# A change to a kernel

A Trainium2 kernel in raw Bass. Each change is traced through the code before it is run; then its result is given, and at the end why.

## The inputs

From the reference program:

~~~python
kernel_name = 'mk_seq_postln_d1_jaxref_r4_386a6e'
_drawn_inputs = setup_inputs
def setup_inputs(seed: int=0):
    np.random.seed(seed)
    _w = jnp.asarray
    def _L0_attn_setup():
        import jax, jax.numpy as jnp
        import numpy as np
        B, N, D = (2, 1024, 512)
        H, DH, W = (8, 128, 128)
        SCALE = 8.0
        def _l2norm(t):
            return t / jnp.maximum(jnp.linalg.norm(t, axis=-1, keepdims=True), 1e-12)
        key = jax.random.key(seed)
        ks = jax.random.split(key, 5)
        return {'x': jax.random.normal(ks[0], (B, N, D), jnp.float32), 'Wq': jax.random.normal(ks[1], (H * DH, D), jnp.float32) * 0.02, 'Wkv': jax.random.normal(ks[2], (2 * H * DH, D), jnp.float32) * 0.02, 'q_scale': jnp.ones((DH,), jnp.float32), 'k_scale': jnp.ones((DH,), jnp.float32), 'Wg': jax.random.normal(ks[3], (H, D), jnp.float32) * 0.02, 'bg': jnp.zeros((H,), jnp.float32), 'Wo': jax.random.normal(ks[4], (D, H * DH), jnp.float32) * 0.02}
    _L0_attn_in = _L0_attn_setup()
    def _L0_ffn_setup():
        import jax, jax.numpy as jnp
        import numpy as np
        B, S, DIM = (2, 512, 512)
        INTER = 256
        E = 8
        K = 2
        N_SHARED = 1
        ROUTE_SCALE = 1.0
        key = jax.random.key(seed)
        ks = jax.random.split(key, 8)
        s_in = 1.0 / np.sqrt(DIM)
        s_hid = 1.0 / np.sqrt(INTER)
        return {'x': jax.random.normal(ks[0], (B, S, DIM), dtype=jnp.float32), 'gate_w': jax.random.normal(ks[1], (E, DIM), dtype=jnp.float32) * s_in, 'w1': jax.random.normal(ks[2], (E, INTER, DIM), dtype=jnp.float32) * s_in, 'w2': jax.random.normal(ks[3], (E, DIM, INTER), dtype=jnp.float32) * s_hid, 'w3': jax.random.normal(ks[4], (E, INTER, DIM), dtype=jnp.float32) * s_in, 'ws1': jax.random.normal(ks[5], (N_SHARED * INTER, DIM), dtype=jnp.float32) * s_in, 'ws2': jax.random.normal(ks[6], (DIM, N_SHARED * INTER), dtype=jnp.float32) * s_hid, 'ws3': jax.random.normal(ks[7], (N_SHARED * INTER, DIM), dtype=jnp.float32) * s_in}
    _L0_ffn_in = _L0_ffn_setup()
    _d = {'L0_attn_x': _L0_attn_in['x'], 'L0_attn_Wq': _L0_attn_in['Wq'], 'L0_attn_Wkv': _L0_attn_in['Wkv'], 'L0_attn_q_scale': _L0_attn_in['q_scale'], 'L0_attn_k_scale': _L0_attn_in['k_scale'], 'L0_attn_Wg': _L0_attn_in['Wg'], 'L0_attn_bg': _L0_attn_in['bg'], 'L0_attn_Wo': _L0_attn_in['Wo'], 'L0_ffn_gate_w': _L0_ffn_in['gate_w'], 'L0_ffn_w1': _L0_ffn_in['w1'], 'L0_ffn_w2': _L0_ffn_in['w2'], 'L0_ffn_w3': _L0_ffn_in['w3'], 'L0_ffn_ws1': _L0_ffn_in['ws1'], 'L0_ffn_ws2': _L0_ffn_in['ws2'], 'L0_ffn_ws3': _L0_ffn_in['ws3']}
    _x0 = _d['L0_attn_x']
    _d['L0_attn_x'] = jax.random.normal(jax.random.fold_in(jax.random.key(seed), 1), (4, 1024, 512), dtype=_x0.dtype)
    del _x0
    return _d
def setup_inputs(seed=0):
    import zlib
    import numpy as np
    out = dict(_drawn_inputs(seed))
    spreads = {'L0_attn_q_scale': (1.0, 0.6), 'L0_attn_k_scale': (1.0, 0.6), 'L0_attn_bg': (0.0, 0.8)}
    factors = {'L0_attn_Wq': 2.705, 'L0_attn_Wg': 5.837}
    for name, (base, spread) in spreads.items():
        noise = np.random.default_rng([zlib.crc32(name.encode()), seed]).standard_normal(out[name].shape)
        drawn = base * np.exp(spread * noise) if base else spread * noise
        out[name] = jnp.asarray(drawn.astype(out[name].dtype))
    for name, factor in factors.items():
        out[name] = (out[name] * factor).astype(out[name].dtype)
    return out
~~~

## The kernel

This version passes the check below. Parts that the changes do not touch are left out, as marked.

~~~python
from contextlib import ExitStack
import concourse.bass as bass
from concourse import mybir
ALU = mybir.AluOpType
ACT = mybir.ActivationFunctionType
F32 = mybir.dt.float32
F32R = mybir.dt.float32r
BF16 = mybir.dt.bfloat16
U32 = mybir.dt.uint32
I32 = mybir.dt.int32
AX_X = mybir.AxisListType.X
P = 128
D = 512
# ... lines 14 to 16 left out
NT = T // P
BLOCKS = 8
E = 8
I = 256
IC = I // P
EPS = 1e-5
BIG = 1e38
GRP = 512
HPG = GRP // P
NX = (2 * T + E * (P - 1)) // P
# ... lines 27 to 31 left out
NQ = NX + NT
# ... lines 33 to 36 left out
def block_kernel(nc, x, xT, wqkvT, woT, wo, wgT, bg, qs, ks, gateT, w13T, w2T, out):
    x2_d = nc.dram_tensor("x2_d", [T, D], F32, kind="Internal").ap()
    slot_d = nc.dram_tensor("slot_d", [SLOTS, 2], F32, kind="Internal").ap()
    eo_d = nc.dram_tensor("eo_d", [2 * T + 4 * P, D], F32, kind="Internal").ap()
    zero_d = nc.dram_tensor("zero_d", [P, D], F32, kind="Internal").ap()
    with ExitStack() as ctx:
        def sem(name):
            return ctx.enter_context(nc.semaphore(name))
        def sbuf(stack, name, shape, dt=F32):
            return stack.enter_context(nc.sbuf_tensor(name, shape, dt))
        bank = [ctx.enter_context(nc.psum_tensor(f"bank{i}", [P, GRP], F32)) for i in range(8)]
        psA, psS, psT, psO, psY = bank[0:2], bank[2:4], bank[4:6], bank[6], bank[7]
        ident = sbuf(ctx, "ident", [P, P])
        rstd = sbuf(ctx, "rstd", [P, 1])
        nhalf = sbuf(ctx, "nhalf", [P, HPG])
        bn6 = sbuf(ctx, "bn6", [P, 6])
# ... lines 53 to 136 left out
        ga = sbuf(s3, "ga", [P, 4, 2, D])
        gb = sbuf(s3, "gb", [P, 4, 2, D])
        oo = sbuf(s3, "oo", [P, 2, 2, D])
        mv2 = sbuf(s3, "mv2", [P, 2, 2, 2])
        rs2 = sbuf(s3, "rs2", [P, 2, 2])
# ... lines 142 to 256 left out
        w13_in = [sem(f"w13_in{i}") for i in range(E)]
        f_hi = sem("f_hi")
        f_lo = sem("f_lo")
        sh_lo = sem("sh_lo")
        sh2_in = sem("sh2_in")
        sh2_hi = sem("sh2_hi")
        sh2_lo = sem("sh2_lo")
        w2_in = [sem(f"w2_in{i}") for i in range(2)]
        w2_hi = sem("w2_hi")
        w2_lo = sem("w2_lo")
        gt_lo = sem("gt_lo")
        bx_in = [sem(f"bx_in{i}") for i in range(5)]
        bxg_in = [sem(f"bxg_in{i}") for i in range(4)]
        idxc_s = sem("idxc_s")
        dstc_s = sem("dstc_s")
        tx_s = sem("tx_s")
        bx_hi = sem("bx_hi")
        bx_lo = sem("bx_lo")
        h_s = sem("h_s")
        sil_s = sem("sil_s")
        g_s = sem("g_s")
        tg_s = sem("tg_s")
        gt_s = sem("gt_s")
        eo_s = sem("eo_s")
        res_s2 = sem("res_s2")
        wres_s = sem("wres_s")
        eo_out = [sem(f"eo_out{i}") for i in range(4)]
        exo_out = [sem(f"exo_out{i}") for i in range(4)]
        g_in = [sem(f"g_in{i}") for i in range(4)]
        zero_in = sem("zero_in")
        zero_out = sem("zero_out")
        gab_s = sem("gab_s")
        y_s = sem("y_s")
        fbn = sem("fbn")
        fmv = sem("fmv")
        fve = sem("fve")
        frs = sem("frs")
        fnm = sem("fnm")
        o_s = sem("o_s")
        o_out = [sem(f"o_out{i}") for i in range(2)]
        turns = {e.engine: sem(f"turns{n}") for n, e in enumerate((nc.sync, nc.gpsimd, nc.vector, nc.tensor))}
        block = ctx.enter_context(nc.Block())
        PROJ = ["q0", "k0", "q1", "k1", "v0", "v1", "v2"]
        QKV_COLS = {"q0": 0, "k0": H * P, "q1": GRP, "k1": H * P + GRP, "v0": 2 * H * P, "v1": 2 * H * P + GRP,
                    "v2": 2 * H * P + GRP + GRP // 2}
        QKV_WIDTH = {"v1": GRP // 2, "v2": GRP // 2 + H + E}
        PROJ_QK = ["q0", "k0", "q1", "k1"]
        W_LOADS = ["q0", "k0", "q1", "k1", "v0", "v1"]
        def projected(s, name):
            return 7 * s + PROJ.index(name) + 1
        NW = 8
        FIRST_BANK = {"q0": bank[0], "k0": bank[1], "q1": bank[2], "k1": bank[3], "v0": bank[4], "v1": bank[5], "v2": psY}
        def in_steps(eng, step):
            for s in range(3 * G):
                step(s, s % G, group=((s - 4) // G if s >= 4 else None))
            with eng.Fori(3, NG) as i:
                for j in range(G):
                    step(G * i + j, j, middle=True, group=i - 2)
        def routed(g, k):
            return 2 + RS * g + k
        def settled(eng):
            eng.sem_inc(turns[eng.engine], 1)
        def stages(s, middle):
            return (middle or s < NT), (middle or 1 <= s <= NT), (middle or s >= 2)
        def kind(q):
            return None if q < 0 or q >= NQ else "ex" if S1 <= q < S1 + NX else "sh"
        def row(q, q0):
            return q - S1 if kind(q0) == "ex" else q if q0 < S1 else q - NX
        def interior(q):
            return S1 + 4 <= q < S1 + NX - 4
        def taken(q, q0):
            return (res_s2 if kind(q0) == "sh" else wres_s), row(q, q0) + 1
        def stored(q, q0):
            return (eo_out if kind(q0) == "sh" else exo_out)[q0 % 4], 4 * (row(q, q0) - q0 % 4) + 16
        def result(q0):
            return eo[:, q0 % 4, :] if q0 % 4 < 2 else eo_b[:, q0 % 4 - 2, :]
        def place(q0):
            return (q0 + 2) % 4 if kind(q0) == "ex" else row(q0, q0) % 5
        def rows_of(q0):
            b = place(q0)
            return bx[:, b, :] if b < 4 else bx2[:, b - 4, :]
        def landed(q, q0):
            if kind(q0) == "ex":
                return bxg_in[place(q0)], 4 * (row(q, q0) - q0 % 4) + 16
            return bx_in[place(q0)], 16 * (row(q, q0) // 5 + 1)
        def place_free(q, q0):
            if kind(q0) == "ex" and q0 >= S1 + 4:
                return tx_s, q - 3
            before = max(p for p in range(q0) if place(p) == place(q0))
            return tx_s, before + 1
        def tile_steps(eng, step):
            for q in range(3, S1 + 8):
                step(q, q)
            with eng.Fori((S1 + 8) // 4, (S1 + NX - 4) // 4) as i:
                for k in range(4):
                    step(4 * i + k, S1 + 8 + k)
            for q in range(S1 + NX - 4, NQ + 1):
                step(q, q)
        PAIRS = NT // 2
        FIRST = S1 + NX
# ... lines 357 to 362 stand in the diff
        assert sorted(ORDER) == list(range(PAIRS))
        assert all(c < EARLY or at >= 2 * c + 2 - S1 for c, at in zip(ORDER, AT))
        AFTER = range(PAIRS, PAIRS + 2)
        def pair_at(q0):
            return AT.index(q0 - FIRST) if q0 - FIRST in AT else None
        def z_of(n):
            c = ORDER[n]
            return ga[:, n % 4, :, :] if c < EARLY else zs[:, 2 * c - S1:2 * c - S1 + 2, :]
        def lates(n):
            return sum(1 for c in ORDER[:n + 1] if c >= EARLY)
        @block.sync
        def _(sp):
            sp.dma_start(xt[:, 0, :, :], xT[:, 0:P].rearrange("(c p) n -> p c n", p=P)).then_inc(xt_in[0], 16)
            for n in range(6):
                c0 = [0, H * P, GRP, H * P + GRP, 2 * H * P, 2 * H * P + GRP][n]
                sp.dma_start(stage[n], wqkvT[:, c0:c0 + GRP].rearrange("(c p) n -> p c n", p=P)).then_inc(w_in[n], 16)
                if n == 3:
                    sp.dma_start(wo_n[:, :, :], wo.rearrange("(c p) k -> p c k", p=P)).then_inc(wo_n_in, 16)
            def weights(e):
                src = w13T[e, :, :].rearrange("(c p) n -> p c n", p=P)
                sp.dma_start(w13_f[e][:, :, :], src).then_inc(w13_in[e], 16)
            def load(q, q0):
                sp.dma_start(rows_of(q0), x2_d[row(q, q0) * P:(row(q, q0) + 1) * P, :]).then_inc(bx_in[place(q0)], 16)
            def store_rows(w, par):
                sp.wait_ge(x2_s, w + 1)
                settled(sp)
                for dst in (x2_d, eo_d):
                    sp.dma_start(dst[bass.ds(w * P, P), :], xr[:, par, 0:D]).then_inc(x2_out[par], 16)
                sp.dma_start(eo_d[bass.ds(w * P + T, P), :], zero_d).then_inc(zero_out, 16)
            def step(s, j, middle=False, group=None):
# ... lines 393 to 427 left out
            for q in range(3):
                load(q, q)
            weights(0)
            sp.wait_ge(sim_s, 4 * NT)
            sp.dma_start(sh2_raw[:, :, :], w2T[E, :, :].rearrange("(c p) n -> p c n", p=P)).then_inc(sh2_in, 16)
            load(3, 3)
            store_rows(NT - 2, 0)
            weights(1)
            weights(2)
            weights(3)
            store_rows(NT - 1, 1)
            sp.wait_ge(wo_s, 2 * NT)
            load(4, 4)
            def load_second(q, q0):
                b = q0 % 2
                if q0 >= S1 + 2:
                    sp.wait_ge(w2_lo, row(q, q0) - 1)
                    settled(sp)
                e = nc.values_load(expert_of[0:1, bass.ds(row(q, q0), 1)], engines=[mybir.EngineType.SP], min_val=0,
                                   max_val=E - 1, skip_runtime_bounds_check_because="it is a count cut off at E - 1")
                sp.dma_start(w2_raw[:, b, :, :],
                             w2T[bass.ds(e, 1), :, :].rearrange("a (c p) n -> p (a c) n", p=P)).then_inc(w2_in[b], 16)
            def load_pair(n):
                b, c = n % 4, ORDER[n]
                if n >= 4:
                    sp.wait_ge(o_s, 2 * (n - 4) + 2)
                for dst, src in ((ga, eo_d), (gb, eo_d[T:2 * T, :])):
                    sp.dma_start(dst[:, b, :, :],
                                 src[c * 2 * P:(c + 1) * 2 * P, :].rearrange("(t p) n -> p t n", p=P))\
                      .then_inc(g_in[b], 16)
            def store_pair(n):
                c = ORDER[n]
                for k in range(2):
                    sp.wait_ge(o_s, 2 * n + k + 1)
                    sp.dma_start(out[(2 * c + k) * P:(2 * c + k + 1) * P, :], oo[:, n % 2, k, :]).then_inc(o_out[n % 2], 16)
            def combine(n):
                if 2 <= n:
                    store_pair(n - 2)
                if n + 2 < PAIRS:
                    load_pair(n + 2)
            def step(q, q0):
                par = q0 % 2
                if q0 + 1 == S1:
                    sp.wait_ge(experts_s, 1)
                if kind(q0 + 1) == "ex":
                    load_second(q + 1, q0 + 1)
                for k in ((5, 6) if q0 == 3 else (q0 + 3,)):
                    if kind(k) == "sh":
                        sp.wait_ge(*place_free(k, k))
                        load(k, k)
                if 3 <= q0 < E - 1:
                    weights(q0 + 1)
                if q0 == FIRST + 2:
                    for i in range(4):
                        sp.wait_ge(exo_out[i], 16 * NX // 4)
                    sp.wait_ge(h_s, FIRST)
                    load_pair(0)
                    load_pair(1)
                if pair_at(q0) is not None:
                    combine(pair_at(q0))
            tile_steps(sp, step)
            for n in AFTER:
                combine(n)
            for q in o_out:
                sp.wait_ge(q, 16 * NT // 2)
        @block.gpsimd
        def _(pool):
            def split_x(s, par, first=False):
# ... lines 496 to 501 left out
                pool.tensor_tensor(xl[:, par, :, :], xt[:, par, :, :], xh[:, par, :, :].bitcast(F32), ALU.subtract)\
# ... lines 503 to 508 left out
            pool.memset(nhalf[:, :], -0.5).then_inc(consts, 1)
# ... lines 510 to 564 left out
            def next_ids(g):
                pool.wait_ge(scat, 32 * G * (g + 1))
                settled(pool)
                pool.tensor_scalar(rec[:, :, :, 0], rec[:, :, :, 0], float(G * P), None, ALU.add).then_inc(rec_id, 1)
            def power(n, first=False):
# ... lines 570 to 572 left out
                pool.tensor_tensor(rnorm[:, :], ssmax[:, :], nhalf[:, :], ALU.pow).then_inc(rn_s, 1)
            def normalise(u, g):
                pool.wait_ge(gs_s, 2 * u + g + 1)
                pool.wait_ge(exp_s, 2 * u + g + 1)
                pool.tensor_tensor(pp[:, g * HPG:(g + 1) * HPG, :], pp[:, g * HPG:(g + 1) * HPG, :],
                                   gs[:, g * HPG:(g + 1) * HPG].unsqueeze(2).to_broadcast([P, HPG, 2 * P]),
                                   ALU.mult).then_inc(pn_s, 1)
            def row_power(w):
                pool.wait_ge(ve_s, w + 1)
                pool.tensor_tensor(rstd[:, :], vareps[:, :], nhalf[:, 0:1], ALU.pow).then_inc(rstd_s, 1)
# ... lines 583 to 607 left out
            pool.tensor_tensor(sh13l[:, :, :], sh_raw[:, :, :], sh13h[:, :, :].bitcast(F32), ALU.subtract).then_inc(sh_lo, 1)
# ... lines 609 to 618 left out
                pool.wait_ge(scat, 16 * NSC)
                pool.indirect_dma_start(out=slot_t[0:NX, :], out_offset=None, in_=slot_d.rearrange("(r c) a -> r (c a)", c=P),
                                        in_offset=bass.IndirectOffsetOnAxis(blk_u[0:NX, 0:1], 0)).then_inc(tok_in, 16)
            def gather(q, q0):
                b = place(q0)
                pool.wait_ge(*place_free(q, q0))
                settled(pool)
                pool.tensor_copy(idxc[:, b, :], idx_u[:, bass.ds(row(q, q0), 1)]).then_inc(idxc_s, 1)
                pool.wait_ge(idxc_s, row(q, q0) + 1)
                settled(pool)
                pool.indirect_dma_start(out=bx[:, b, :], out_offset=None, in_=x2_d,
                                        in_offset=bass.IndirectOffsetOnAxis(idxc[:, b, :], 0)).then_inc(bxg_in[b], 16)
            def scatter_results(q, q0):
                if q0 >= S1 + 4:
                    pool.wait_ge(*stored(q - 4, q0 - 4))
                    settled(pool)
                pool.tensor_copy(dstc[:, q0 % 4, :], dst_u[:, bass.ds(row(q, q0), 1)]).then_inc(dstc_s, 1)
                pool.wait_ge(*taken(q, q0))
                settled(pool)
                pool.wait_ge(dstc_s, row(q, q0) + 1)
                settled(pool)
                if q0 == S1:
                    pool.wait_ge(zero_out, 16 * (NT + 4))
                    for i in eo_out:
                        pool.wait_ge(i, 16 * S1 // 4)
                pool.indirect_dma_start(out=eo_d, out_offset=bass.IndirectOffsetOnAxis(dstc[:, q0 % 4, :], 0),
                                        in_=result(q0), in_offset=None, compute_op=ALU.add).then_inc(exo_out[q0 % 4], 16)
            def z_store(k, k0):
                if k0 == 0:
                    for i in x2_out:
# ... lines 649 to 654 stand in the diff
                pool.tensor_tensor(ga[:, b, :, :], ga[:, b, :, :], gb[:, b, :, :], ALU.add).then_inc(gab_s, 1)
            def pair_power(n):
                b = n % 2
                pool.wait_ge(fmv, 2 * n + 2)
                if n >= 2:
                    pool.wait_ge(o_s, 2 * n - 2)
                pool.tensor_scalar(rs2[:, b, :], mv2[:, b, :, 1], EPS, None, ALU.add).then_inc(fve, 1)
                pool.tensor_scalar(nm2[:, b, :], mv2[:, b, :, 0], -1.0, None, ALU.mult).then_inc(fve, 1)
                pool.wait_ge(fve, 2 * n + 2)
                pool.tensor_tensor(rs2[:, b, :], rs2[:, b, :], nhalf[:, 0:2], ALU.pow).then_inc(frs, 1)
                pool.wait_ge(frs, n + 1)
                pool.tensor_tensor(nm2[:, b, :], nm2[:, b, :], rs2[:, b, :], ALU.mult).then_inc(fnm, 1)
            def step(q, q0):
                if kind(q0 + 3) == "ex":
                    if q0 + 3 == S1:
                        pool.wait_ge(idx_s, 1)
                        for i in x2_out:
                            pool.wait_ge(i, 32 * NT // 2)
                    gather(q + 3, q0 + 3)
                for k in ((0, 1) if q0 == 3 else (q0 - 2,)):
                    if k < S1:
                        z_store(k, k)
                if q0 == 6:
                    slot_table()
                if kind(q0 - 1) == "ex":
                    scatter_results(q - 1, q0 - 1)
                if q0 == FIRST + 2:
                    add_pair(0)
                if pair_at(q0) is not None:
# ... lines 684 to 690 stand in the diff
            act.dma_start(wgs[:, 0, :, :], wgT.rearrange("(c p) n -> p c n", p=P)).then_inc(wg_in, 16)
            act.dma_start(wgs[:, 1, :, :], gateT.rearrange("(c p) n -> p c n", p=P)).then_inc(wg_in, 16)
            act.dma_start(bgb[:, :], bg.partition_broadcast(P)).then_inc(small_in, 16)
            act.dma_start(qks[:, :], qs.rearrange("(p a) -> p a", a=1)).then_inc(small_in, 16)
            act.dma_start(ksc[:, :], ks.rearrange("(p a) -> p a", a=1)).then_inc(small_in, 16)
            def weight_high(n):
                if n < 6:
                    act.wait_ge(w_in[n], 16)
                    c0 = QKV_COLS[W_LOADS[n]]
                    act.activation(wh[:, :, c0:c0 + GRP], stage[n], ACT.Copy).then_inc(w_hi, 1)
                else:
                    c = slice((n - 6) * HPG, (n - 5) * HPG)
                    act.wait_ge(wo_in[n - 6], 16)
                    act.activation(woh[:, c, 0:D], wo_raw[:, c, 0:D], ACT.Copy).then_inc(w_hi, 1)
            weight_high(0)
            act.wait_ge(wg_in, 32)
            act.activation(wh[:, :, 3 * H * P:3 * H * P + H], wgs[:, 0, :, :], ACT.Copy)
            weight_high(1)
            weight_high(2)
            def weight_hi(e, chunks=slice(0, DC)):
                act.wait_ge(w13_in[e], 16)
                act.activation(w13h[:, e, chunks, :], w13_f[e][:, chunks, :], ACT.Copy).then_inc(f_hi, 1)
            def split_b(q, q0):
                par = q0 % 2
                act.wait_ge(tx_s, q + 1)
                if q0 >= 2:
                    act.wait_ge(h_s, q - 1)
                act.activation(bh[:, par, :, :], bank[par][:, :], ACT.Copy).then_inc(bx_hi, 1)
            def squares(s, j, n, first=False):
                act.wait_ge(proj, projected(s, PROJ_QK[j]))
# ... lines 721 to 824 left out
            def turned(q, q0):
                par = q0 % 2
                act.wait_ge(tg_s, q + 1)
                if q0 >= 2:
                    act.wait_ge(eo_s, q - 1)
                act.activation(gTh[:, par, :, :], bank[4 + par][:, 0:I], ACT.Copy).then_inc(gt_s, 1)
            def silu(q, q0):
# ... lines 832 to 835 left out
                act.activation(gg[:, par, :], bank[2 + par][:, 0:I], ACT.Silu).then_inc(sil_s, 1)
            def second_hi(q, q0):
                par = q0 % 2
                act.wait_ge(w2_in[par], 8 * (row(q, q0) - par) + 16)
                if q0 >= S1 + 2:
                    act.wait_ge(eo_s, q - 1)
                act.activation(w2h[:, par, :, :], w2_raw[:, par, :, :], ACT.Copy).then_inc(w2_hi, 1)
            def take_shared(q, q0):
                act.wait_ge(eo_s, q + 1)
# ... lines 845 to 847 left out
                act.activation(dst, bank[6 + q0 % 2][:, :], ACT.Copy).then_inc(res_s2, 1)
# ... lines 849 to 855 left out
            act.wait_ge(proj, 7 * NT)
            act.wait_ge(x_lo, NT + 1)
            act.activation(sh13h[:, :, :], sh_raw[:, :, :], ACT.Copy).then_inc(f_hi, 1)
            heads_T(u, 1, u % 2, True)
            route_exp(NG - 2)
            split_b(0, 0)
            exps(u, 0)
            split_b(1, 1)
            exps(u, 1)
            p_T(u, 0, False)
            o_high(u, 0, False)
            p_T(u, 1, False)
            o_high(u, 1, False)
            silu(0, 0)
            silu(1, 1)
            split_b(2, 2)
            shared_second()
            turned(0, 0)
            split_b(3, 3)
            turned(1, 1)
            silu(2, 2)
            route_exp(NG - 1)
            take_shared(0, 0)
            take_shared(1, 1)
            def normalise(n):
                act.wait_ge(fnm, n + 1)
                for k in range(2):
                    if n >= 2:
                        act.wait_ge(o_out[n % 2], 32 * (n // 2))
# ... lines 885 to 891 stand in the diff
                if q0 + 1 < NQ:
                    split_b(q + 1, q0 + 1)
                turned(q - 1, q0 - 1)
                if kind(q0) == "ex":
                    second_hi(q, q0)
                if 0 <= q0 - HIGH_AT < E:
                    weight_hi(q0 - HIGH_AT)
                if q0 < NQ:
                    silu(q, q0)
                if kind(q0 - 1) == "ex":
                    act.wait_ge(eo_s, q)
# ... lines 903 to 909 stand in the diff
            tile_steps(act, step)
            for n in AFTER:
                combine(n)
        @block.tensor
        def _(pe):
            def turn_tokens(q, q0):
                par = q0 % 2
                pe.wait_ge(*landed(q, q0))
                if q0 >= 2:
                    pe.wait_ge(bx_lo, q - 1)
                for c in range(DC):
                    mm = pe.transpose(bank[par][:, c * P:(c + 1) * P], rows_of(q0)[:, c * P:(c + 1) * P], ident[:, :])
                mm.then_inc(tx_s, 1)
            def expert_at(j):
                settled(pe)
                return nc.values_load(expert_of[0:1, bass.ds(j, 1)], engines=[mybir.EngineType.PE], min_val=0,
                                      max_val=E - 1, skip_runtime_bounds_check_because="it is a count cut off at E - 1")
            def hidden(q, q0, e=None, chunks=range(DC)):
                par = q0 % 2
                pe.wait_ge(bx_lo, q + 1)
                if q0 >= 2:
                    pe.wait_ge(g_s, q - 1)
                if q0 == 0:
                    pe.wait_ge(sh_lo, 1)
                if q0 == S1:
                    pe.wait_ge(f_lo, E)
                if kind(q0) == "ex":
                    hi, lo = (w[:, bass.ds(e, 1), :, :].rearrange("p a c n -> p (a c) n") for w in (w13h, w13l))
                else:
                    hi, lo = sh13h[:, :, :], sh13l[:, :, :]
                for c in chunks:
                    for k, (a, b) in enumerate(((bh, hi), (bh, lo), (bl, hi))):
                        mm = pe.matmul(bank[2 + par][:, :], a[:, par, c, :], b[:, c, :], start=(c == 0 and k == 0),
# ... lines 943 to 945 left out
            def turn_g(q, q0):
# ... lines 947 to 950 left out
                for m in range(IC):
                    mm = pe.transpose(bank[4 + par][:, m * P:(m + 1) * P], gg[:, par, m * P:(m + 1) * P], ident[:, :])
                mm.then_inc(tg_s, 1)
            def expert_out(q, q0):
# ... lines 955 to 960 left out
                if kind(q0) == "ex":
# ... lines 962 to 965 left out
                for m in range(IC):
                    for k, (a, b) in enumerate(((gTh, hi), (gTh, lo), (gTl, hi))):
                        mm = pe.matmul(bank[6 + par][:, :], a[:, par, m, :], b[:, m, :], start=(m == 0 and k == 0),
                                       stop=(m == IC - 1 and k == 2))
                mm.then_inc(eo_s, 1)
# ... lines 971 to 1175 left out
            def step(q, q0):
                if q0 == SLOT_Q:
# ... lines 1178 to 1180 left out
                    for n in range(2):
                        pe.transpose(bank[4 + q0 % 2][:, I + n * NX:I + (n + 1) * NX], rows[:, :, n], ident[0:NX, 0:NX])\
                          .then_inc(tok_turned, 1)
                if q0 + 1 < NQ:
# ... lines 1185 to 1187 left out
                e = expert_at(row(q, q0)) if kind(q0) == "ex" else None
                turn_g(q - 1, q0 - 1)
                if q0 < NQ:
                    hidden(q, q0, e)
                if q0 == 3:
                    pe.wait_ge(gt_lo, 2)
                    count_choices(NG - 1, bank[4 + q0 % 2][:, I:GRP])
# ... lines 1195 to 1197 left out
        def _(dve):
            dve.memset(vv[:, 1, :, :], 0.0).then_inc(kv_clear, 1)
            def weight_low(n):
# ... lines 1201 to 1206 left out
                dve.tensor_tensor(lo, raw, hi.bitcast(F32), ALU.subtract).then_inc(w_lo, 1)
            weight_low(0)
            dve.wait_ge(gate_sum, 1)
            dve.scalar_tensor_tensor(out=wgs[:, 1, :, :], in0=psO[:, 0:E].unsqueeze(1).to_broadcast([P, DC, E]),
                                     scalar=-1.0 / D, in1=wgs[:, 1, :, :], op0=ALU.mult, op1=ALU.add)\
# ... lines 1212 to 1215 left out
            dve.scalar_tensor_tensor(out=qks[:, :], in0=qks[:, :], scalar=-8.0, in1=ksc[:, :],
                                     op0=ALU.mult, op1=ALU.mult).then_inc(qks_s, 1)
            def weight_lo(e, half):
                c = slice(half * DC // 2, (half + 1) * DC // 2)
                dve.wait_ge(f_hi, e + 2)
                ins = dve.tensor_tensor(w13l[:, e, c, :], w13_f[e][:, c, :], w13h[:, e, c, :].bitcast(F32), ALU.subtract)
                if half == 1:
                    ins.then_inc(f_lo, 1)
            def split_b(q, q0):
                par = q0 % 2
                dve.wait_ge(bx_hi, q + 1)
                dve.tensor_tensor(bl[:, par, :, :].rearrange("p c n -> p (c n)"), bank[par][:, :],
                                  bh[:, par, :, :].rearrange("p c n -> p (c n)").bitcast(F32), ALU.subtract)\
                   .then_inc(bx_lo, 1)
            def sums(s, j, first=False):
# ... lines 1231 to 1234 left out
                dve.tensor_reduce(ssum[:, :], sq[:, :].rearrange("p (h d) -> p h d", d=P), AX_X, ALU.add)\
# ... lines 1236 to 1240 left out
            def scale(s, j, attn_on):
# ... lines 1242 to 1246 left out
                dve.tensor_tensor(qkn[:, j, :].rearrange("p (h d) -> p h d", d=P),
                                  b[:, :].rearrange("p (h d) -> p h d", d=P),
                                  rnorm[:, :].unsqueeze(2).to_broadcast([P, HPG, P]), ALU.mult).then_inc(scaled, 1)
            def heads_low(u, g, upar, first):
# ... lines 1251 to 1256 left out
                dve.scalar_tensor_tensor(out=qTl[:, heads, :].rearrange("p h d -> p (h d)"), in0=psT[0][:, :],
                                         scalar=qks[:, 0:1], in1=qTh[:, heads, :].rearrange("p h d -> p (h d)").bitcast(F32),
                                         op0=ALU.mult, op1=ALU.subtract).then_inc(trev, 1)
                dve.wait_ge(qk_hi, 4 * u + 2 * g + 2)
                dve.tensor_tensor(kTl[:, upar, heads, :].rearrange("p h d -> p (h d)"), psT[1][:, :],
                                  kTh[:, upar, heads, :].rearrange("p h d -> p (h d)").bitcast(F32), ALU.subtract)\
                   .then_inc(trev, 1)
            def mask_max(u, g, upar, first, banks=range(2)):
                for b in banks:
# ... lines 1266 to 1270 left out
                    for hh in range(2):
                        h = g * HPG + 2 * b + hh
                        dve.tensor_tensor_reduce(
                            pp[:, h, :], psS[b][:, hh * 2 * P:(hh + 1) * 2 * P],
                            mask[:, 1 - upar:3 - upar, :].rearrange("p k j -> p (k j)"), 1.0, 3e38, ALU.add, ALU.min,
                            neg_mx[:, h:h + 1]).then_inc(masked, 1)
            def gate_scale(u, g, first):
# ... lines 1278 to 1281 left out
                dve.scalar_tensor_tensor(out=gden[:, c], in0=ez[:, c], scalar=1.0, in1=esum[:, c],
                                         op0=ALU.add, op1=ALU.mult).then_inc(gden_s, 1)
# ... lines 1284 to 1287 left out
            def o_low(u, g):
                dve.wait_ge(o_hi, 2 * u + g + 1)
                dve.tensor_tensor(ol[:, g * HPG:(g + 1) * HPG, :].rearrange("p h d -> p (h d)"), psO[:, :],
                                  oh[:, g * HPG:(g + 1) * HPG, :].rearrange("p h d -> p (h d)").bitcast(F32),
                                  ALU.subtract).then_inc(o_lo, 1)
            def add_gate(s, par, first=False, early=False):
# ... lines 1294 to 1296 left out
                dve.tensor_tensor(zb[:, :], psY[:, GRP // 2:GRP // 2 + H], bgb[:, :], ALU.add)
# ... lines 1298 to 1300 left out
            def gate_low():
                dve.wait_ge(wg_split, 1)
                for n, cols in enumerate((slice(3 * H * P, 3 * H * P + H), slice(3 * H * P + H, NCOL))):
                    ins = dve.tensor_tensor(wl[:, :, cols], wgs[:, n, :, :], wh[:, :, cols].bitcast(F32), ALU.subtract)
# ... lines 1305 to 1320 left out
            def layernorm_stats(src, n, bn, m, v, prev):
                dve.bn_stats(bn6[:, :], src).then_inc(bn, 1)
                dve.wait_ge(bn, n + 1)
                settled(dve)
                dve.bn_aggr(mv[:, :], bn6[:, :]).then_inc(m, 1)
# ... lines 1326 to 1328 left out
                dve.tensor_scalar(vareps[:, :], mv[:, 1:2], EPS, None, ALU.add).then_inc(v, 1)
            def add_rows(w, par, half):
                if half == 0:
# ... lines 1332 to 1334 left out
                    dve.tensor_tensor(xr[:, par, D // 2:DG], psA[1][:, 0:DG - D // 2], xr[:, par, D // 2:DG], ALU.add)\
                       .then_inc(res_s, 1)
                else:
                    dve.wait_ge(wo_s, 2 * w + 2)
                    dve.tensor_tensor(xr[:, par, 0:D // 2], psY[:, 0:D // 2], xr[:, par, 0:D // 2], ALU.add)\
# ... lines 1340 to 1343 left out
            def finish_rows(w, par, t):
                dve.wait_ge(rstd_s, w + 1)
                dve.tensor_scalar(xr[:, par, :], xr[:, par, :], mv[:, 0:1], rstd[:, 0:1], ALU.subtract, ALU.mult)\
# ... lines 1347 to 1357 left out
            def route_shift(g, n):
                dve.wait_ge(lg_read, G * g + G)
                chained(dve.tensor_reduce(r_m[:, :], logits[:, :, :], AX_X, ALU.max), g - 1, n)
                chained(dve.tensor_tensor(shifted[:, :, :], logits[:, :, :], per_tile(r_m[:, :]), ALU.subtract), g - 1, n + 1)
            def route_choose(g, first=False, last=False):
# ... lines 1363 to 1368 left out
                chained(dve.tensor_reduce(r_m[:, :], scores_e[:, :, :], AX_X, ALU.add), g, 1)
                chained(dve.reciprocal(r_m[:, :], r_m[:, :]), g, 2)
                chained(dve.tensor_tensor(scores_e[:, :, :], scores_e[:, :, :], per_tile(r_m[:, :]), ALU.mult), g, 3)
                for k, (src, chosen) in enumerate(((scores_e, first_e), (left, second_e))):
# ... lines 1373 to 1375 left out
                    chained(dve.tensor_tensor(work[:, :, :], work[:, :, :], per_expert(rev[:, :]), ALU.mult), g, n + 2)
# ... lines 1377 to 1379 left out
                    if k == 0:
                        chained(dve.scalar_tensor_tensor(out=left[:, :, :], in0=chosen[:, :, :], scalar=-2.0,
                                                         in1=scores_e[:, :, :], op0=ALU.mult, op1=ALU.add), g, 9)
                chained(dve.tensor_tensor(both_e[:, :, :], first_e[:, :, :], second_e[:, :, :], ALU.add), g, 15)
            def route_rank(g, count, n):
                dve.wait_ge(counts, n)
                chained(dve.tensor_tensor(rank[:, :, :], count[:, 0:G * E].rearrange("p (t e) -> p t e", e=E),
                                          per_expert(carry[:, :]), ALU.add), g, 16)
                chained(dve.tensor_tensor(carry[:, :], count[:, G * E:G * E + E], carry[:, :], ALU.add), g, 17)
            def route_slots(g, n=20, dst=slot_u):
                for k, chosen in enumerate((first_e, second_e)):
                    chained(dve.tensor_tensor(work[:, :, :], rank[:, :, :], chosen[:, :, :], ALU.mult), g, n + 2 * k)
                    chained(dve.tensor_reduce(slot_w4[:, k, :], work[:, :, :], AX_X, ALU.add), g, n + 1 + 2 * k)
                chained(dve.tensor_copy(dst[:, :, :], slot_w4[:, :, :]), g, n + 4)
            def step(s, j, middle=False, group=None):
# ... lines 1395 to 1433 left out
                if u_first:
                    dve.wait_ge(wog_hi, 1)
                    dve.tensor_tensor(wol[:, :, D:DG], psO[:, 0:H * E].rearrange("p (h e) -> p h e", e=E),
                                      woh[:, :, D:DG].bitcast(F32), ALU.subtract).then_inc(wog_lo, 1)
# ... lines 1438 to 1450 left out
            def set_mask(s, i, first=False):
                if not first:
                    dve.wait_ge(masked, 8 * (s - 1))
                dve.tensor_scalar(mask[:, 2, :], mask[:, 0, :], flag[:, bass.ds(i, 1)], None, ALU.add)\
# ... lines 1455 to 1457 left out
            def gate_hidden(q, q0):
                par = q0 % 2
                dve.wait_ge(sil_s, q + 1)
                dve.tensor_tensor(gg[:, par, :], bank[2 + par][:, I:2 * I], gg[:, par, :], ALU.mult).then_inc(g_s, 1)
            def turned_low(q, q0):
# ... lines 1463 to 1466 left out
                if q0 >= 2:
                    dve.wait_ge(eo_s, q - 1)
                dve.tensor_tensor(gTl[:, par, :, :].rearrange("p c n -> p (c n)"), bank[4 + par][:, 0:I],
                                  gTh[:, par, :, :].rearrange("p c n -> p (c n)").bitcast(F32), ALU.subtract)\
                   .then_inc(gt_lo, 1)
            def second_low(q, q0):
                par = q0 % 2
                dve.wait_ge(w2_hi, row(q, q0) + 1)
                dve.tensor_tensor(w2l[:, par, :, :], w2_raw[:, par, :, :], w2h[:, par, :, :].bitcast(F32), ALU.subtract)\
# ... lines 1476 to 1496 left out
            dve.tensor_tensor(sh2l[:, :, :], sh2_raw[:, :, :], sh2h[:, :, :].bitcast(F32), ALU.subtract).then_inc(sh2_lo, 1)
# ... lines 1498 to 1514 left out
            def place_blocks():
                dve.wait_ge(b_const, 4)
                then(dve.tensor_tensor(small[:, 0, :], carry[:, :], e_base[:, :], ALU.subtract))
                then(dve.tensor_scalar(small_i[:, 0, :], small[:, 0, :], float(P - 1), None, ALU.add))
                then(dve.tensor_scalar(small_i[:, 1, :], small_i[:, 0, :], 7, None, ALU.arith_shift_right))
                then(dve.tensor_copy(small[:, 1, :], small_i[:, 1, :]))
                then(dve.tensor_tensor_scan(small[:, 2, :], ones_e[:, :], small[:, 1, :], 0.0, ALU.mult, ALU.add))
                then(dve.tensor_scalar(small[:, 3, :], small[:, 1, :], -1.0, float(T // P), ALU.mult, ALU.add))
                then(dve.tensor_scalar(small[:, 4, :], small[:, 2, :], jp[:, 0:1], None, ALU.is_le))
                then(dve.tensor_tensor(small[:, 5, :], small[:, 4, :], small[:, 3, :], ALU.mult))
                then(dve.tensor_reduce(blk_f[:, 0:1], small[:, 5, :], AX_X, ALU.add))
                then(dve.tensor_tensor(blk_f[:, 1:2], blk_f[:, 0:1], jp[:, 0:1], ALU.add))
                dve.tensor_copy(blk_u[:, 0:1], blk_f[:, 1:2]).then_inc(blk_s, 1)
            def place_experts():
                then(dve.tensor_tensor(jx[:, :, :], jx[:, :, :], small[:, 2, :].unsqueeze(1).to_broadcast([P, NX, E]),
                                       ALU.is_ge))
                then(dve.tensor_reduce(slot_f[:, 0, :], jx[:, :, :], AX_X, ALU.add))
                dve.tensor_scalar(expert_of[:, :], slot_f[:, 0, :], float(E - 1), None, ALU.min).then_inc(experts_s, 1)
            def slot_contents():
                b = bank[4 + SLOT_Q % 2]
                dve.wait_ge(experts_s, 1)
                dve.wait_ge(tok_turned, 2)
                then(dve.tensor_copy(slot_f[:, 0, :], b[:, I:I + NX]))
                then(dve.tensor_copy(slot_w[:, :], b[:, I + NX:I + 2 * NX]))
                then(dve.scalar_tensor_tensor(out=slot_f[:, 1, :], in0=slot_f[:, 0, :], scalar=float(2 * T),
                                              in1=jp128[:, :], op0=ALU.is_ge, op1=ALU.mult))
                then(dve.tensor_tensor(slot_f[:, 1, :], slot_f[:, 0, :], slot_f[:, 1, :], ALU.add))
                then(dve.tensor_copy(dst_u[:, :], slot_f[:, 1, :]))
                then(dve.tensor_scalar(slot_f[:, 1, :], slot_f[:, 0, :], float(T), float(T), ALU.is_ge, ALU.mult))
                then(dve.tensor_tensor(slot_f[:, 0, :], slot_f[:, 0, :], slot_f[:, 1, :], ALU.subtract))
                dve.tensor_scalar(idx_u[:, :], slot_f[:, 0, :], float(T - 1), None, ALU.min).then_inc(idx_s, 1)
            def total(n):
                b = n % 2
                z = z_of(n)
                dve.wait_ge(gab_s, n + 1)
                if ORDER[n] >= EARLY:
                    dve.wait_ge(res_s2, 2 * ORDER[n] + 2)
                    dve.tensor_tensor(z, z, ga[:, n % 4, :, :], ALU.add).then_inc(y_s, 1)
                    dve.wait_ge(y_s, lates(n))
                if n >= 2:
                    dve.wait_ge(fnm, n - 1)
                for k in range(2):
                    m = 2 * n + k
                    if m > 0:
                        dve.wait_ge(fmv, m)
# ... lines 1560 to 1567 stand in the diff
                    slot_contents()
                if q0 + 1 < NQ:
                    split_b(q + 1, q0 + 1)
                turned_low(q - 1, q0 - 1)
                if 0 <= q0 - LOW_AT < E:
                    weight_lo(q0 - LOW_AT, 0)
                if q0 == 3:
                    route_rank(NG - 1, bank[4 + q0 % 2][:, I:], NG)
                    route_slots(NG - 1, 18, slot_last)
                if q0 < NQ:
                    gate_hidden(q, q0)
                if q0 == 4:
                    place_blocks()
                if q0 == 5:
                    place_experts()
                if 0 <= q0 - LOW_AT < E:
                    weight_lo(q0 - LOW_AT, 1)
                if kind(q0) == "ex":
# ... lines 1586 to 1591 stand in the diff
_INS = ["x", "xT", "wqkvT", "woT", "wo", "wgT", "bg", "qs", "ks", "gateT", "w13T", "w2T"]
def kernel(**inputs):
    import numpy as _np
    import concourse.bacc as _bacc
    from concourse import mybir as _mybir
    from concourse.bass_utils import run_bass_kernel_spmd as _run
    a = {k: _np.asarray(v) for k, v in inputs.items()}
    x = a["L0_attn_x"].reshape(T, D)
    w13 = _np.concatenate([_np.concatenate([a["L0_ffn_w1"], a["L0_ffn_w3"]], axis=1),
                           _np.concatenate([a["L0_ffn_ws1"], a["L0_ffn_ws3"]], axis=0)[None]], axis=0)
    w2 = _np.concatenate([a["L0_ffn_w2"], a["L0_ffn_ws2"][None]], axis=0)
    laid = {
        "x": x,
        "xT": _np.pad(x.T, ((0, 0), (0, P))),
        "wqkvT": _np.concatenate([a["L0_attn_Wq"], a["L0_attn_Wkv"]], axis=0).T,
        "woT": a["L0_attn_Wo"].T,
        "wo": a["L0_attn_Wo"],
        "wgT": a["L0_attn_Wg"].T,
        "bg": a["L0_attn_bg"],
        "qs": a["L0_attn_q_scale"],
        "ks": a["L0_attn_k_scale"],
        "gateT": a["L0_ffn_gate_w"].T,
        "w13T": w13.transpose(0, 2, 1),
        "w2T": w2.transpose(0, 2, 1),
    }
    nc = _bacc.Bacc("TRN2", target_bir_lowering=False, num_devices=1, dynamic_dma_scratch_size=4096)
    arrays, args = {}, []
    for name in _INS:
        arr = _np.ascontiguousarray(laid[name])
        arrays[f"in_{name}"] = arr
        args.append(nc.dram_tensor(f"in_{name}", arr.shape, _mybir.dt.from_np(arr.dtype), kind="ExternalInput").ap())
    out = nc.dram_tensor("out_0", (T, D), F32, kind="ExternalOutput").ap()
# ... lines 1624 to 1626 left out
~~~

## The check

Each version is built for the chip and then run in the instruction-level simulator with its race detector on. The run must end, and the outputs must be finite and agree with the reference within bounds. A version can fail by a data race, a semaphore race, a deadlock, NaN or inf, wrong values, a read of memory that it has not written, or a refusal by the build. The simulator fills memory that was never written with NaN and refuses most reads of bytes that still belong to an earlier tile.

## Change 1, to the kernel above

~~~diff
--- before.py
+++ after.py
@@ -357,6 +357,7 @@
         SLOT_Q = S1 - 3
         LOW_AT = 4
         HIGH_AT = 3
+        LAST = PAIRS - 1
         EARLY = S1 // 2
         ORDER = [6, 0, 7, 1, 8, 9, 2, 10, 3, 11, 4, 12, 5, 13, 14, 15]
         AT = [3, 4, 5, 6, 7, 8, 10, 11, 12, 13, 14, 15, 16, 17, 18, 20]
@@ -649,6 +650,10 @@
                         pool.wait_ge(i, 32 * NT // 2)
                 pool.wait_ge(*taken(k, k0))
                 pool.dma_start(eo_d[k * P:(k + 1) * P, :], result(k0), accum_op=ALU.add).then_inc(eo_out[k0 % 4], 16)
+            def tile_power(k):
+                r = rs2[:, LAST % 2, k:k + 1]
+                pool.wait_ge(fve, 2 * LAST + k + 1)
+                pool.tensor_tensor(r, r, nhalf[:, 0:1], ALU.pow).then_inc(frs, 1)
             def add_pair(n):
                 b = n % 4
                 pool.wait_ge(g_in[b], 32 * (n // 4) + 32)
@@ -684,7 +689,10 @@
                     n = pair_at(q0)
                     if n + 1 < PAIRS:
                         add_pair(n + 1)
-                    pair_power(n)
+                    if n < LAST:
+                        pair_power(n)
+                if q0 >= NQ - 1:
+                    tile_power(q0 - NQ + 1)
             tile_steps(pool, step)
         @block.scalar
         def _(act):
@@ -885,7 +893,7 @@
                     act.activation(oo[:, n % 2, k, :], z_of(n)[:, k, :], ACT.Identity, bias=nm2[:, n % 2, k:k + 1],
                                    scale=rs2[:, n % 2, k:k + 1]).then_inc(o_s, 1)
             def combine(n):
-                if 1 <= n <= PAIRS:
+                if 1 <= n <= LAST:
                     normalise(n - 1)
             def step(q, q0):
                 par = q0 % 2
@@ -903,7 +911,7 @@
                     act.wait_ge(*stored(q - 5, q0 - 5))
                     act.activation(result(q0 - 1), bank[6 + 1 - par][:, :], ACT.Copy,
                                    scale=slot_w[:, bass.ds(row(q - 1, q0 - 1), 1)]).then_inc(wres_s, 1)
-                if kind(q0 - 1) == "sh":
+                if kind(q0 - 1) == "sh" and q0 - 1 < NQ - 2:
                     take_shared(q - 1, q0 - 1)
                 if pair_at(q0) is not None:
                     combine(pair_at(q0))
@@ -1560,8 +1568,28 @@
                     dve.bn_stats(bn6[:, :], z[:, k, :]).then_inc(fbn, 1)
                     dve.wait_ge(fbn, m + 1)
                     dve.bn_aggr(mv2[:, b, k, :], bn6[:, :]).then_inc(fmv, 1)
+            def finish_tile(k):
+                z, b = z_of(LAST)[:, k, :], LAST % 2
+                dve.wait_ge(gab_s, LAST + 1)
+                dve.wait_ge(eo_s, NQ - 1 + k)
+                dve.tensor_tensor(z, bank[6 + (NQ + k) % 2][:, :], ga[:, LAST % 4, k, :], ALU.add).then_inc(y_s, 1)
+                dve.wait_ge(y_s, lates(LAST) + k)
+                if k == 0:
+                    dve.wait_ge(fnm, LAST - 1)
+                m = 2 * LAST + k
+                dve.wait_ge(fmv, m)
+                dve.bn_stats(bn6[:, :], z).then_inc(fbn, 1)
+                dve.wait_ge(fbn, m + 1)
+                dve.bn_aggr(mv2[:, b, k, :], bn6[:, :]).then_inc(fmv, 1)
+                dve.wait_ge(fmv, m + 1)
+                dve.tensor_scalar(rs2[:, b, k:k + 1], mv2[:, b, k, 1:2], EPS, None, ALU.add).then_inc(fve, 1)
+                dve.wait_ge(frs, LAST + 1 + k)
+                if k == 0:
+                    dve.wait_ge(o_out[b], 32 * (LAST // 2))
+                dve.tensor_scalar(oo[:, b, k, :], z, mv2[:, b, k, 0:1], rs2[:, b, k:k + 1], ALU.subtract, ALU.mult)\
+                   .then_inc(o_s, 1)
             def combine(n):
-                if n < PAIRS:
+                if n < LAST:
                     total(n)
             def step(q, q0):
                 if q0 == SLOT_Q:
@@ -1586,6 +1614,8 @@
                     second_low(q, q0)
                 if pair_at(q0) is not None:
                     combine(pair_at(q0))
+                if q0 >= NQ - 1:
+                    finish_tile(q0 - NQ + 1)
             tile_steps(dve, step)
             for n in AFTER:
                 combine(n)
~~~

### Trace

1. Hunks in order.
   - Constants: `LAST = PAIRS - 1`.
   - Pool: new `tile_power(k)` waits `fve`, raises `rs2[:, LAST % 2, k:k + 1]` to -0.5 and increments `frs`.
   - Pool step: `pair_power` runs only for n < LAST; `tile_power` runs at q0 = NQ-1 and NQ.
   - ACT: `combine` normalises only pairs 0 to LAST-1.
   - ACT: `take_shared` is dropped for tiles NQ-2 and NQ-1 (`res_s2`, `zs`).
   - DVE: new `finish_tile(k)` reads bank 6/7 and `ga`; writes `zs`, `bn6`, `mv2`, `rs2` and `oo`; increments `y_s, fbn, fmv, fve, o_s`.
   - DVE: `combine` calls `total` only for n < LAST; its step calls `finish_tile` at q0 = NQ-1 and NQ.

2. Numbers. x has 4*1024 rows, so T = 4096, NT = 32, PAIRS = 16, LAST = 15. The assert `at >= 2 * c + 2 - S1` with c = 15, at = 20 gives S1 >= 12. Steps end at q0 = NQ, and NQ - FIRST = 32 - S1 must be at least 20, so S1 = 12 and NQ = FIRST + 20. The printed formula gives NX = 71, but `tile_steps` needs S1+NX-4 divisible by 4, which points to 72 in the omitted lines 27 to 31. The conclusions need only NQ = FIRST + 20. Pair 13 falls at NQ-3, pair 14 at NQ-2 and pair 15 at NQ.

3. Are the bank and tile right? For k=0, `eo_s >= NQ-1` means tile NQ-2 is done, and its bank is 6+(NQ-2)%2 = 6+NQ%2. For k=1, `eo_s >= NQ` means tile NQ-1, in the other bank. The rows are 30 and 31, which is pair 15, and `z_of(15)` is `zs[:, 18:20]`. DVE reads one PSUM input and one SBUF input, fp32. No later matmul targets either bank. The values match what ACT used to copy.

4. Which readers lose by the dropped `take_shared`? `res_s2` now ends at 30. `total(14)` waits for 2*14+2 = 30, given by tile NQ-3 in ACT's step NQ-2. A reuse wait in `expert_out` (its lines are omitted) for tile NQ-1 would concern tile NQ-3, count 30. Nothing printed wants 31 or 32.

5. Can finish_tile(0) deadlock?
   - `gab_s >= 16` comes from `add_pair(15)`, issued by Pool at NQ-2.
   - `load_pair(15)` is issued at SP's combine(13), with `o_s >= 24`.
   - `y_s`: `lates(15)` = 10; nine late pairs precede, so its own increments make 10, then 11.
   - `fnm >= 14` comes from pair 13.
   - `fmv` goes from 30 to 31. `fve` has 30 from Pool's pairs 0 to 14 and becomes 31, which `tile_power(0)` wants.
   - `frs` has 15 and becomes 16, which DVE wants.
   - `o_out[1] >= 224` is seven stored odd pairs. The last is pair 13, stored in SP's combine(15) after `o_s` 28, which ACT's normalise(13) at its step NQ-2 provides.

   Finish_tile(1) wants 32 and 17 in the same way. No cycle appears.

6. Is the write of `rs2[:, 1, 0:1]` ordered after ACT's normalise(13) reads it? The old `pair_power(15)` waited `o_s >= 28`; the new DVE write does not. Yet `turned_low` for tile NQ-2 and `eo_s >= NQ-1` follow ACT's `turned(NQ-2)` in ACT step NQ-1, which comes after normalise(13) in step NQ-2. The Trainium skill (page "TensorE: Matmul & The Clock Gate") describes ACT's queue as strict FIFO. The exact wait in `turned_low` is in omitted lines, so this ordering is not proved word for word, but the data flow demands it. `mv2[:, 1]` is covered by `fnm >= 14`, and `oo[:, 1]` by `o_out[1] >= 224`.

7. Who increments `o_s` now? Until this change only ACT did, two per pair, so a count named a tile. Now ACT gives 1 to 30 and DVE gives two more. SP reads by count: `sp.wait_ge(o_s, 2 * n + k + 1)`, so store_pair(14) wants 29 and then 30, and store_pair(15) wants 31 and 32. Is ACT's normalise(14) finished before DVE's first `o_s` increment?
   - Normalise(14) runs at ACT's combine(15), step q0 = NQ, after `turned(NQ-1)`.
   - DVE's finish_tile(0) runs at the end of DVE's step NQ-1.
   - Its waits are `gab_s` (Pool), `eo_s >= NQ-1` (PE, tile NQ-2), `y_s`, `fbn` and `fmv` (its own), `fnm >= 14` (pair 13), `frs >= 16` (Pool) and `o_out[1] >= 224` (pair 13).
   - PE's tile NQ-2 needs ACT only through step NQ-1.

   None of these follows normalise(14).

8. Following that order through: with `o_s` at 28, DVE may make it 29 for tile 30. SP, in AFTER's combine(16), passes `wait_ge(o_s, 29)` and stores `oo[:, 0, 0, :]`, which ACT may not have written for pair 14. Could `o_out` hold SP back? Store_pair(13) is already issued by then and the two waits come straight after it. Even on a schedule where ACT comes first in time, the wait for 29 can be met by ACT's or by DVE's increment, with no edge between them. Waits 30 and 31 are equally ambiguous.

9. Does `fve` share this? Pool's pair_power(14) adds two (28 to 30), then waits `fve >= 2 * n + 2` = 30. DVE's new increment needs `gab_s >= 16`, and add_pair(15) is issued before pair_power(14) on Pool. `fnm >= 14` covers pair 13 only. So DVE's `fve` is unordered with Pool's increments 29 and 30, and Pool's wait at 30 can be met by one Pool and one DVE increment, before nm2 or rs2 of pair 14 has landed. This is a second instance. `frs`, by contrast, stays with Pool alone.

10. Operands of the new instructions: Pool's `pow` on [P,1] in SBUF is legal like `row_power`. The final `tensor_scalar` with two [P,1] fp32 pointer scalars matches the form of `finish_rows`. Its reads of z, mv2 and rs2 follow `fmv`, `y_s` and `frs`. No space is added.

11. Weighing: the arithmetic and banks are right, and no cycle is found. Two semaphores gain an unordered second incrementing engine, and counted waits on both can be satisfied by the wrong one. This holds on every schedule as a missing order, whereas stale stored data or a data race needs a particular timing. The forecast is a reported semaphore race, on `fve` at 30 or `o_s` at 29 and up, with a data race on `oo` as the nearest alternative.

Verdict before the run: it fails with a semaphore race (chance of passing: 8 in 100).

### Result

The version failed with a semaphore race.

~~~text
SemaphoreRace: DVE (I-9086) increments semaphore 237:fve from 30 to 31 and is not ordered after Pool (I-1530)'s wait for it >= 30, which can be met by Pool (I-1527) (incremented it to 29), Pool (I-1528) (incremented it to 30) and also by Pool (I-1527) (incremented it to 29) and this update: on hardware the wait may pass after either.
~~~

## Trying a fix

Step 9 found it: DVE's `fve` increment 30 to 31 can meet Pool's wait for 30, whose own increments are I-1527 and I-1528. Waiting for `fnm` 15 orders DVE after that wait. Steps 7 and 8 found the twin on `o_s`; DVE's own `y_s` should signal the last pair.

~~~diff
--- before.py
+++ after.py
@@ -460,5 +460,8 @@
                 c = ORDER[n]
                 for k in range(2):
-                    sp.wait_ge(o_s, 2 * n + k + 1)
+                    if n < LAST:
+                        sp.wait_ge(o_s, 2 * n + k + 1)
+                    else:
+                        sp.wait_ge(y_s, lates(n) + 2 * k + 1)
                     sp.dma_start(out[(2 * c + k) * P:(2 * c + k + 1) * P, :], oo[:, n % 2, k, :]).then_inc(o_out[n % 2], 16)
             def combine(n):
@@ -1574,7 +1577,7 @@
                 dve.wait_ge(eo_s, NQ - 1 + k)
                 dve.tensor_tensor(z, bank[6 + (NQ + k) % 2][:, :], ga[:, LAST % 4, k, :], ALU.add).then_inc(y_s, 1)
-                dve.wait_ge(y_s, lates(LAST) + k)
+                dve.wait_ge(y_s, lates(LAST) + 2 * k)
                 if k == 0:
-                    dve.wait_ge(fnm, LAST - 1)
+                    dve.wait_ge(fnm, LAST)
                 m = 2 * LAST + k
                 dve.wait_ge(fmv, m)
@@ -1588,5 +1591,5 @@
                     dve.wait_ge(o_out[b], 32 * (LAST // 2))
                 dve.tensor_scalar(oo[:, b, k, :], z, mv2[:, b, k, 0:1], rs2[:, b, k:k + 1], ALU.subtract, ALU.mult)\
-                   .then_inc(o_s, 1)
+                   .then_inc(y_s, 1)
             def combine(n):
                 if n < LAST:
~~~

`fnm` reaches 15 after Pool's `fve` wait for 30, from a `pair_power(14)` that needs nothing of `finish_tile`, so no cycle arises. `o_s` belongs to ACT alone and ends at 30. `y_s` belongs to DVE: adds make 10 and 12, outputs 11 and 13, and SP waits for 11 and 13. The main risk is a hidden race on `rs2[:, 1, 0:1]`, whose ordering after `normalise(13)` rests on left-out waits. Chance of passing: 84 in 100.

The patched version passed the check.

The check finds no race on `fve` or `o_s` in the patched version; no hunk was tested alone, and the patched version was not run on a chip. The patch cures the fault. It gives up one overlap: statistics of tile 30 now wait for pair 14's `fnm`, though only the later `fve` increment needed that. The order on `rs2[:, 1, 0:1]` does not rest on left-out waits, as the text of the fix says. In DVE's step NQ-1, `gate_hidden` waits `sil_s` for NQ before `finish_tile(0)`. That count comes from ACT's `silu` in its step NQ-1, which follows `normalise(13)` in step NQ-2. No further place shows in the printed lines.

## Why change 1 failed

An increment that a counted wait did not count, and that could stand in for one it counted, must be ordered after that wait, or after the increments that the wait counted. DVE's `fve` increment to 31 is ordered after neither. Before the change only Pool incremented `fve`, in program order, so `pool.wait_ge(fve, 2 * n + 2)` could name its pair, and only ACT incremented `o_s`.

Whether a chip would be harmed through `fve` is unclear. The write that the wait may not count is nm2's, and Pool rereads nm2, on the same partitions, only behind its wait for `frs` at 15. The Trainium skill ("GPSIMD Engine Reference") warns of partitions that a different core wrote, and says a core starts the next instruction after its own share. No chip was run.

The trace in hindsight. Step 9 decided it: the same semaphore, the wait at 30 and the missing edge past pair 13. One phrase there is false: "before nm2 or rs2 of pair 14 has landed". The message counts I-1527's increment, which is rs2's, in the mix, and DVE has only one `fve` increment before it needs `frs` at 16; only nm2's write can be missing when that wait passes.

Steps 7 and 8 name a second fault, on `o_s`. The message does not report it. The code supports it: `finish_tile(0)` need not follow ACT's normalise(14), so SP could store `oo` early, which could put wrong rows out on a chip (not run). The patched version lacks it, since DVE signals its outputs on `y_s` and store_pair(15) waits for 11 and 13 there.

NX = 72 in step 2 and the `turned_low` wait in step 6 rest on omitted lines. Step 6 is wrong to conclude that the order after normalise(13) is therefore unproved: the printed `dve.wait_ge(sil_s, q + 1)` in `gate_hidden` gives it.

To carry over. When a peeled last iteration moves to another engine but keeps incrementing the loop's counting semaphores, check for each one that the new increment is ordered after every wait on it that does not count it, or after the increments which that wait counts. Where it is not, add that order, or signal on a semaphore that only the new engine increments.
